# A change to a kernel

A Trainium2 kernel in raw Bass. Each change is traced through the code before it is run; then its result is given, and at the end why.

## The inputs

The reference program's inputs, by name, type and shape:

~~~text
x: float32 [1024, 512]
src: int32 [16384]
dst: int32 [16384]
edge_weight: float32 [16384]
L0_gnn_W: float32 [512, 512]
L0_gnn_bias: float32 [512]
L0_ffn_Wg: float32 [64, 512]
L0_ffn_bg: float32 [64]
L0_ffn_gamma: float32 [64, 512]
L0_ffn_beta: float32 [64, 512]
L0_ffn_W1: float32 [64, 512, 256]
L0_ffn_b1: float32 [64, 256]
L0_ffn_W3: float32 [64, 512, 256]
L0_ffn_b3: float32 [64, 256]
L0_ffn_W2: float32 [64, 256, 512]
L0_ffn_b2: float32 [64, 512]
L0_ffn_gs: float32 [512]
L0_ffn_bs: float32 [512]
L0_ffn_Ws1: float32 [512, 32]
L0_ffn_bs1: float32 [32]
L0_ffn_Ws3: float32 [512, 32]
L0_ffn_bs3: float32 [32]
L0_ffn_Ws2: float32 [32, 512]
L0_ffn_bs2: float32 [512]
~~~

## The kernel

This version passes the check below. Parts that the changes do not touch are left out, as marked.

~~~python
import numpy as np
import concourse.bass as bass
from concourse import mybir
from contextlib import ExitStack
N, D = 1024, 512
EDGES = 16384
EXPERTS, HID, HS = 64, 256, 32
EPS = 1e-5
P = 128
NB = N // P
DC = D // P
HC = HID // P
TILES = EDGES // P
WIN = 16
QUAD = 4
QUADS = TILES // QUAD
# ... lines 17 to 23 stand in the diff
LIST = 2 * N
CHUNKS = LIST // CAP
PAIRS = EXPERTS // 2
OVER = 2 * N // CAP
STEPS = N // P
REC = 2
RING = 8
SLOTS = RING // 2 + 2
XG, AHEAD = 4, 4
YS = 4
NOWHERE = 60000.0
def moe_gnn(nc, x, src, dst, ew, W, bias, Wg, bg, gamma, beta, W1, b1, W3, b3, W2, b2,
# ... lines 36 to 40 left out
    ds = bass.ds
    ctx = ExitStack()
    with ctx:
        def sb(name, shape, dt=f32):
            return ctx.enter_context(nc.sbuf_tensor(name, shape, dt))
        def sem(name):
            return ctx.enter_context(nc.semaphore(name))
        nx_rows = nc.dram_tensor("nx_rows", (N, D), f32).ap()
        slots = nc.dram_tensor("slots", (EXPERTS * LIST + P, REC), f32).ap()
        totals = nc.dram_tensor("totals", (2 * N, D), f32).ap()
        w13 = sb("w13", [P, RING, 2, DC, HID])
        w2 = sb("w2", [P, RING, HC, D])
        X = sb("X", [P, NB, D])
        A = sb("A", [P, (N + WIN) * 8])
        HW = sb("HW", [P, NB, D])
        GW = sb("GW", [P, DC, D])
        osl = sb("osl", [P, 2, 8, P])
        M = sb("M", [P, 2, QUAD, P])
        xh = sb("xh", [P, 2, D])
        xhT = sb("xhT", [P, 2, DC, P])
        AT = sb("AT", [P, 2, NB, P])
        eT = sb("eT", [P, 3, P])
        wrow = sb("wrow", [1, 2 * TILES + 2 * QUADS])
        neg_base = wrow[:, 0:TILES]
# ... lines 65 to 67 left out
        rounds_sb = sb("rounds_sb", [1, 2], i32)
        ident = sb("ident", [P, P])
        ones = sb("ones", [P, P])
        iota = sb("iota", [P, P])
# ... lines 72 to 76 left out
        gT = sb("gT", [P, DC, EXPERTS])
        bT = sb("bT", [P, DC, EXPERTS])
        b13T = sb("b13T", [P, 2, HC, EXPERTS])
# ... lines 80 to 83 left out
        raw_wg, raw_g, raw_b, raw_b13 = (w2[0:64, RING - 2 + i // 2, i % 2, :].rearrange("e (c d) -> e c d", c=DC) for i in range(4))
        edge_src, edge_dst = xhT[:, 0, 0, :].bitcast(i32), xhT[:, 0, 1, :].bitcast(i32)
        edge_w = xhT[:, 0, 2, :]
        d8 = xhT[:, 0, 3, :].bitcast(i32)
        shi = xhT[:, 1, 0, :].bitcast(i32)
        slo = xhT[:, 1, 1, :].bitcast(i32)
        key = xhT[:, 1, 2, :]
# ... lines 91 to 97 stand in the diff
        quad_max, sum_row = M[0:1, 1, 0, 0:QUADS], M[0:1, 1, 1, :]
        spread, over_most, reach, general = (M[0:1, 1, 2, i:i + 1] for i in range(4))
        reach_i = M[0:1, 1, 2, 4:5].bitcast(i32)
        biasB = M[:, 0, :, :].rearrange("p a b -> p (a b)")
        stackB = M[0:97, 1, :, :].rearrange("p a b -> p (a b)")
        route_buf = osl[:, :, :, :].rearrange("p a b c -> p (a b c)")
        nx = [route_buf[:, 512:1024], xh[:, 0, :]]
        tmp = route_buf[:, 1024:1536]
        nxT = [xhT[:, i, :, :] for i in range(2)]
# ... lines 107 to 118 left out
        before = GW[:, 0, 256:384]
        place = [a.rearrange("p (k n) -> p k n", k=2) for a in (GW[:, 0, 384:512], eT[:, 2, :])]
        value = [a.rearrange("p (k a e) -> p k a e", k=2, a=REC) for a in (
            route_buf[:, 256:512], eT[:, 0:2, :].rearrange("p a t -> p (a t)"))]
        other = route_buf[:, 1856:1920]
        shifted = stats[:, 0:NB * 2 * REC].rearrange("p (s k a) -> p s k a", k=2, a=REC)
        stackT = [GW[0:97, 2 + i // 4, 128 * (i % 4):128 * (i % 4) + 128] for i in range(NB)]
        SLOT_W = 2 * 2 * DC * HID
        SLOT = SLOT_W + 2 * HC * D
        in_A, in_HW, in_AT = A[:, 0:SLOT], HW[:, :, :].rearrange("p b d -> p (b d)"), AT[:, :, :, :].rearrange("p a k n -> p (a k n)")
        up_flat = [w13[:, 2 * v:2 * v + 2, :, :, :].rearrange("p e k c h -> p (e k c h)") for v in range(RING // 2)] + [
            in_A[:, 0:SLOT_W], in_HW]
        down_flat = [w2[:, 2 * v:2 * v + 2, :, :].rearrange("p e m d -> p (e m d)") for v in range(RING // 2)] + [
            in_A[:, SLOT_W:SLOT], in_AT]
        up_w = [a.rearrange("p (e k c h) -> p e k c h", e=2, k=2, c=DC) for a in up_flat]
        down_w = [a.rearrange("p (e m d) -> p e m d", e=2, m=HC) for a in down_flat]
        OS = PAIRS % SLOTS
        xg = [A[:, SLOT + 512 * i:SLOT + 512 * i + 512] for i in range(XG)]
        o = SLOT + 512 * XG
        TOK = A[:, o:o + PAIRS].bitcast(i32)
        DST = A[:, o + PAIRS:o + 2 * PAIRS].bitcast(i32)
# ... lines 140 to 152 left out
        first = tables[0:64, 2:4]
# ... lines 154 to 157 left out
        after = tables[0:64, 48:80]
# ... lines 159 to 173 left out
        rec = small[:, 192:192 + NB * 2 * REC].rearrange("p (s k a) -> p s k a", k=2, a=REC)
# ... lines 175 to 178 left out
        bank = [ctx.enter_context(nc.psum_tensor(f"bank{i}", [P, 512], f32)) for i in range(8)]
# ... lines 180 to 188 left out
        consts = sem("consts")
        sentinel_out = sem("sentinel_out")
# ... lines 191 to 194 left out
        edges_ready = sem("edges_ready")
        slo_ready, base_ready, base_ps = sem("slo_ready"), sem("base_ready"), sem("base_ps")
        raw_transposed = sem("raw_transposed")
# ... lines 198 to 203 left out
        xhT_ps = sem("xhT_ps")
        xhT_ready = sem("xhT_ready")
# ... lines 206 to 212 stand in the diff
        win_chain = sem("win_chain")
        at_ps = sem("at_ps")
# ... lines 215 to 251 left out
        W2v = W2.rearrange("e (p m) d -> p e (m d)", m=HC)
        block = ctx.enter_context(nc.Block())
        @block.sync
        def _(sp):
            edge_view = [a.rearrange("(t p) -> t p", p=P) for a in (dst, src, ew)]
            for to, a in zip((edge_dst, edge_src, edge_w), edge_view):
                sp.dma_start(to, a).then_inc(edges_in, 16)
# ... lines 259 to 265 left out
            for to, a in ((raw_wg, Wg), (raw_g, gamma), (raw_b, beta)):
                sp.dma_start(to, a.rearrange(v3, c=4)).then_inc(raw_in, 16)
            sp.dma_start(raw_b13[:, 0:2, :], b1.rearrange(v3, c=HC)).then_inc(raw_in, 16)
            sp.dma_start(raw_b13[:, 2:4, :], b3.rearrange(v3, c=HC)).then_inc(raw_in, 16)
# ... lines 270 to 272 left out
            sp.dma_start(bc[:, 64:96], bs1.partition_broadcast(P)).then_inc(small_in, 16)
            sp.dma_start(bc[:, 96:128], bs3.partition_broadcast(P)).then_inc(small_in, 16)
# ... lines 275 to 281 stand in the diff
                for k, W13v in enumerate((W1v, W3v)):
                    sp.dma_start(of_kind(up_flat[v], k), W13v[:, 2 * j:2 * j + 2, :]).then_inc(w13_in[v], 16)
            def load_down(j, v):
                sp.dma_start(down_flat[v].rearrange("p (e n) -> p e n", e=2), W2v[:, 2 * j:2 * j + 2, :]).then_inc(w2_in[v], 16)
            for v in range(RING // 2):
                if v == RING // 2 - 1:
                    sp.wait_ge(sentinel_out, 16)
                load_up(v, v)
                if v < RING // 2 - 1:
                    load_down(v, v)
            sp.wait_ge(edges_ready, 3)
            sp.dma_start(biasB, bias.partition_broadcast(P)).then_inc(late_in, 16)
            sp.dma_start(stackB[0:64, :], b2).then_inc(late_in, 16)
            sp.dma_start(stackB[64:96, :], Ws2).then_inc(late_in, 16)
            sp.dma_start(stackB[96:97, :], bs2.unsqueeze(0)).then_inc(late_in, 16)
            sp.wait_ge(raw_transposed, 2)
            load_down(RING // 2 - 1, RING // 2 - 1)
            lists = slots[0:EXPERTS * LIST, :].rearrange("(j h n) r -> j h (n r)", h=2, n=LIST)
            for s in range(NB):
                sp.wait_ge(nx_ready, s + 1)
                sp.dma_start(nx_rows[s * P:(s + 1) * P, :], nx[s % 2]).then_inc(nx_out[s % 2], 16)
                if s == NB - 4:
                    sp.wait_ge(at_ps, 2 * NB)
                    load_up(RING // 2, RING // 2)
                    load_down(RING // 2, RING // 2)
                if s == NB - 2:
                    for i in range(2):
                        sp.wait_ge(rec_out[i], 32 * ((DRAM_BLOCKS + 1 - i) // 2))
                    sp.dma_start(L, lists[:, :, 0:CAP * REC]).then_inc(list_in, 16)
                    sp.wait_ge(out_ps, NB)
                    load_up(RING // 2 + 1, RING // 2 + 1)
                    load_down(RING // 2 + 1, RING // 2 + 1)
            def load_over(t):
                at = sp.value_load(over_at[0:1, ds(t, 1)], min_val=0, max_val=EXPERTS * CHUNKS)
                sp.dma_start(over_list, slots[ds(at * CAP, P), :]).then_inc(over_in, 16)
            def load_over_up(t):
                e = sp.value_load(over_expert[0:1, ds(t, 1)], min_val=0, max_val=EXPERTS - 1)
                for k, W13v in enumerate((W1v, W3v)):
                    sp.dma_start(of_kind(up_flat[OS], k)[:, 0, :], W13v[:, ds(e, 1), :].rearrange("p a n -> p (a n)")).then_inc(w13_in[OS], 16)
            def load_over_down(t):
                e = sp.value_load(over_expert[0:1, ds(t, 1)], min_val=0, max_val=EXPERTS - 1)
                sp.dma_start(down_flat[OS].rearrange("p (e n) -> p e n", e=2)[:, 0, :],
                             W2v[:, ds(e, 1), :].rearrange("p a n -> p (a n)")).then_inc(w2_in[OS], 16)
# ... lines 325 to 340 left out
            R2 = sp.value_load(rounds_sb[0:1, 1:2], min_val=1, max_val=OVER)
# ... lines 342 to 361 left out
        def _(pool):
            g = nc.gpsimd
            g.memset(ones[:, :], 1.0).then_inc(consts, 1)
            pool.wait_ge(consts, 1)
            g.affine_select(out=ident[:, :], in_=ones[:, :], pattern=[[-1, P]], compare_op=ALU.is_equal,
                            fill=0.0, base=0, channel_multiplier=1).then_inc(consts, 1)
            g.iota(iota[:, :], pattern=[[1, P]], base=0, channel_multiplier=0,
                   allow_small_or_imprecise_dtypes=True).then_inc(consts, 1)
            g.iota(spare[:, :], pattern=[[1, 1]], base=N, channel_multiplier=1,
                   allow_small_or_imprecise_dtypes=True).then_inc(consts, 1)
            g.memset(mhalf[:, :], -0.5).then_inc(consts, 1)
            g.iota(rec[:, :, :, 0], pattern=[[P, NB], [0, 2]], base=0, channel_multiplier=1,
# ... lines 374 to 380 stand in the diff
                ins.then_inc(pool_chain, 1)
                pool.wait_ge(pool_chain, pool_n[0])
            def inverse_deviations(blocks, n):
                pool.wait_ge(stats_ready, n)
                c = slice(blocks[0], blocks[-1] + 1)
# ... lines 386 to 395 stand in the diff
                    if not first or h >= 2:
                        pool.wait_ge(m_pool, (half + (h - 1)) * 2)
                        hold(pool)
                    g.tensor_copy(keyw[h % 2], eT[:, 0:3:2, ds(j * 32 + 8 * h, 8)]).then_inc(key_copied, 1)
                    pool.wait_ge(key_copied, half + (h + 1))
                    for q in (2 * h, 2 * h + 1):
                        if first and q in (5, 7):
                            b = q - 3
                            inverse_deviations(range(b, b + 2), b // 2 + 2)
                        if not first or q >= 4:
                            pool.wait_ge(quad_done[q % 2], half + (q // 2 - 1))
                            hold(pool)
                        for k in range(pool_tiles(q, first)):
                            t = (q % 2) * QUAD + k
                            ins = g.tensor_scalar(Mq[q % 4][:, k, :], iota[:, :], keyw[h % 2][:, 0, t:t + 1], keyw[h % 2][:, 1, t:t + 1],
                                                  ALU.is_equal, ALU.mult)
                        ins.then_inc(m_pool, 1)
            pair(0, 0, True)
# ... lines 414 to 419 stand in the diff
                    hold(pool)
                    with pool.Fori(0, NB // 2) as j:
                        pair(r, j, False)
            pool.wait_ge(a_chain, R1 * QUADS + 4)
            hold(pool)
            pool.wait_ge(ws_in, 64)
            for c in range(DC):
                ins = g.tensor_scalar(Wsb[:, c, :], Ws[:, c, :], gs4[:, 1, c:c + 1], None, ALU.mult)
            ins.then_inc(wsb_ready, 1)
            pool.wait_ge(wsb_ready, 1)
            for c in range(DC):
                ins = g.tensor_scalar(Ws[:, c, :], Ws[:, c, :], gs4[:, 0, c:c + 1], None, ALU.mult)
            ins.then_inc(wsb_ready, 1)
            def scatter_records(s):
                pool.wait_ge(rec_ready, s + 1)
                if s == 0:
                    pool.wait_ge(sentinel_out, 16)
                    pool.wait_ge(consts, 8)
                for k in range(2):
                    g.indirect_dma_start(slots, bass.IndirectOffsetOnAxis(ap=slot[:, s, k:k + 1], axis=0),
                                         rec[:, s, k, :], None).then_inc(rec_out[s % 2], 16)
            pool.wait_ge(edges_ready, 3)
            link(g.affine_select(out=before, in_=ones[:, :], pattern=[[1, P]], compare_op=ALU.is_gt,
                                 fill=0.0, base=0, channel_multiplier=-1))
            pool.wait_ge(consts, 8)
            link(g.tensor_scalar(shifted, rec, NOWHERE, None, ALU.subtract))
            def deviations(s):
                pool.wait_ge(mv1_ready, s + 1)
                g.tensor_scalar(ve[:, s, 0:1], mv1[:, s, 1:2], 1.0 + EPS, EPS * EPS, ALU.mult, ALU.add)
                link(g.tensor_scalar(ve[:, s, 1:2], mv1[:, s, 1:2], EPS, None, ALU.add))
                link(g.tensor_tensor(rs[:, s, :], ve[:, s, :], mhalf[:, :], ALU.pow))
                g.tensor_scalar(nm[:, s:s + 1], mv1[:, s, 0:1], rs[:, s, 0:1], -1.0, ALU.mult, ALU.mult).then_inc(nm_ready, 1)
                link(g.tensor_tensor(ratio[:, s:s + 1], ve[:, s, 0:1], rs[:, s, 0:1], ALU.mult))
                g.tensor_tensor(ratio[:, s:s + 1], ratio[:, s:s + 1], rs[:, s, 1:2], ALU.mult).then_inc(ratio_ready, 1)
            def values(t):
# ... lines 455 to 458 left out
                g.tensor_tensor(value[i], oh[i].unsqueeze(2).broadcast_to([P, 2, REC, 64]),
                                shifted[:, t, :, :].unsqueeze(3).broadcast_to([P, 2, REC, 64]), ALU.mult).then_inc(value_ready, 1)
# ... lines 461 to 483 left out
            def gather(index, b):
                g.indirect_dma_start(xg[b], None, nx_rows, bass.IndirectOffsetOnAxis(ap=index, axis=0),
                                     bounds_check=N - 1, oob_is_err=False).then_inc(xg_in[b], 16)
            def scatter(index, b):
                g.indirect_dma_start(totals, bass.IndirectOffsetOnAxis(ap=index, axis=0), ysb[b], None,
                                     bounds_check=2 * N - 1, oob_is_err=False).then_inc(y_out[b], 16)
# ... lines 490 to 508 left out
            R2 = pool.value_load(rounds_sb[0:1, 1:2], min_val=1, max_val=OVER)
# ... lines 510 to 514 left out
                    pool.wait_ge(y_ready, t + (PAIRS + 1))
                    hold(pool)
                    scatter(over_idx[:, 1:2], 0)
# ... lines 518 to 532 stand in the diff
            def pair(j, first, last):
                half = j * 4
                for u in range(2):
                    if u:
# ... lines 537 to 559 stand in the diff
                        for h in range(4):
                            one_hots((r * (NB // 2) + j) * 4, j, h, False)
            def copy_a(s):
                if s >= 2:
                    act.wait_ge(out_ps, s - 1)
                for k in range(2):
                    act.wait_ge(at_ps, 2 * s + k + 1)
                    a.copy(AT[:, s % 2, 4 * k:4 * k + 4, :].rearrange("p k n -> p (k n)"),
                           bank[k][:, :]).then_inc(at_ready, 1)
            copy_a(0)
            for s in range(NB + 2):
                if s + 1 < NB:
                    copy_a(s + 1)
                if s == 0:
                    act.wait_ge(raw_transposed, 1)
                    a.copy(R[:, :, 0:64], bank[6][:, 0:256].rearrange("p (c e) -> p c e", c=DC)).then_inc(raw_evac, 1)
                    a.copy(gT[:, :, :].rearrange("p c e -> p (c e)"), bank[6][:, 256:512]).then_inc(raw_evac, 1)
                    act.wait_ge(raw_transposed, 2)
                    a.copy(bT[:, :, :].rearrange("p c e -> p (c e)"), bank[7][:, 0:256]).then_inc(raw_evac, 1)
                    a.copy(b13T[:, :, :, :].rearrange("p a m e -> p (a m e)"), bank[7][:, 256:512]).then_inc(raw_evac, 1)
                if s >= 2:
                    act.wait_ge(vr_ready, s - 1)
                    a.activation(er[:, 0:64], er[:, 0:64], ACT.Exp, scale=-1.0).then_inc(er_ready, 1)
                    act.wait_ge(vs_ready, s - 1)
                    a.activation(er[:, 64:96], er[:, 64:96], ACT.Exp, scale=-1.0).then_inc(es_ready, 1)
                if 1 <= s <= NB:
# ... lines 586 to 590 left out
                    a.activation(nx[t % 2], X[:, t, :], ACT.Identity, scale=rs[:, t, 0:1], bias=nm[:, t:t + 1]).then_inc(nx_ready, 1)
# ... lines 592 to 594 left out
                    a.copy(nxT[t % 2].rearrange("p c n -> p (c n)"), bank[6][:, :]).then_inc(nxT_ready, 1)
            def hidden(j, b):
                act.wait_ge(h_ps, j + 1)
                a.copy(hraw[b], bank[2 + b][:, :]).then_inc(h_copied, 1)
            def silu(j, b, column):
                act.wait_ge(hT_ps, j + 1)
                for m in range(HC):
                    for h in range(2):
                        ins = a.activation(sl[b][:, m, CAP * h:CAP * h + CAP],
                                           bank[4][:, m * P + CAP * h:m * P + CAP * h + CAP], ACT.Silu,
                                           bias=b13T[:, 0, m, column(h)])
                ins.then_inc(sl_ready, 1)
            def result(j, b, i):
                act.wait_ge(y_ps, j + 1)
                a.copy(ysb[i], bank[6 + b][:, :]).then_inc(y_ready, 1)
# ... lines 610 to 643 left out
        def _(dve):
# ... lines 645 to 654 left out
            def need(*marks):
                dve.wait_ge(dve_chain, max(marks))
            def mean_and_variance(blocks):
# ... lines 658 to 661 left out
                need(c_st)
# ... lines 663 to 665 left out
            v.memset(A[:, 0:A_DVE], 0.0).then_inc(a_chain, 2)
# ... lines 667 to 670 left out
            need(c_d8)
            mark(v.tensor_reduce(mn, d8, AX, ALU.min))
            mark(v.tensor_reduce(mx, d8, AX, ALU.max))
            need(c_hi)
            mark(v.tensor_tensor(key, d8, shi, ALU.add))
            need(c_lo)
            v.tensor_scalar(slof, slo, -1.0, None, ALU.mult).then_inc(edge_prepped, 1)
            for b in range(2, 4):
                c_clear = mark(v.memset(bank[b][:, 0:QW], 0.0))
# ... lines 680 to 682 left out
            of_quad = lambda a: a.unsqueeze(2).broadcast_to([1, QUADS, QUAD])
            mn_row, mx_row = lohi[:, 0, :], lohi[:, 1, :]
            c_row = mark(v.tensor_copy(lohi.rearrange("a b t -> a (b t)"), bank[1][0:1, 0:2 * P]))
            v.tensor_copy(eT[:, :, :].rearrange("p a t -> p (a t)"), bank[0][:, 0:3 * P]).then_inc(slo_ready, 1)
# ... lines 687 to 692 stand in the diff
            c_min = mark(v.tensor_reduce(quad_min, by_quad(mn_row), AX, ALU.min))
            c_max = mark(v.tensor_reduce(quad_max, by_quad(mx_row), AX, ALU.max))
            c_spr = mark(v.tensor_tensor(spread_row, mx_row, mn_row, ALU.subtract))
            need(c_min)
            c_over = mark(v.tensor_tensor(by_quad(over_row), by_quad(mn_row), of_quad(quad_min), ALU.subtract))
            need(c_max)
            c_sum = mark(v.tensor_tensor(quad_max, quad_max, quad_min, ALU.subtract))
            need(c_spr)
            c_s = mark(v.tensor_reduce(spread, spread_row, AX, ALU.max))
            need(c_over)
            c_o = mark(v.tensor_reduce(over_most, over_row, AX, ALU.max))
            need(c_sum)
            mark(v.tensor_reduce(reach, quad_max, AX, ALU.max))
            need(c_s, c_o)
            link(v.tensor_scalar(general, spread, float(TW), None, ALU.is_ge))
            link(v.scalar_tensor_tensor(general, over_most, float(QW - TW), general, ALU.is_gt, ALU.max))
            v.scalar_tensor_tensor(neg_base, over_row, general, mn_row, ALU.mult, ALU.subtract).then_inc(base_ready, 1)
            c_at = mark(v.tensor_scalar(quad_at, quad_min, float(TOP), None, ALU.min))
            c_re = mark(v.tensor_tensor(reach_i, reach, general, ALU.mult))
            need(c_at)
            dve.wait_ge(base_ready, 1)
            c_t = mark(v.scalar_tensor_tensor(by_quad(sum_row), by_quad(neg_base), -1.0, of_quad(quad_at), ALU.mult, ALU.subtract))
            need(c_re)
            link(v.tensor_scalar(reach_i, reach_i, 7, None, ALU.arith_shift_right))
            mark(v.tensor_scalar(rounds_sb[0:1, 0:1], reach_i, 1.0, None, ALU.add))
# ... lines 718 to 727 stand in the diff
                at = dve.value_load(quad_at[0:1, ds(j * 8 + q, 1)], min_val=0, max_val=TOP)
                to = A[:, ds(at, QW)]
                dve.wait_ge(a_chain, done * 2 + (q + 4))
                if not start:
# ... lines 732 to 742 stand in the diff
                    b = j * 2 + u
                    for k in range(pool_tiles(q, with_x and first), QUAD):
                        t = j * 32 + (QUAD * q + k)
                        ins = v.tensor_scalar(Mq[q % 4][:, k, :], iota[:, :], eT[:, 0, ds(t, 1)], eT[:, 2, ds(t, 1)],
# ... lines 747 to 763 stand in the diff
                    if with_x and first and q in (5, 6):
                        dve.wait_ge(rstd_ready, 3)
                        standard_rows(q - 3, q - 5)
                    if with_x and not first and not last and q % 4 == 1:
                        dve.wait_ge(rstd_ready, 5)
                        dve.wait_ge(xhT_ps, b + 1)
                        standard_rows(b + 2, u)
            def all_pairs(r, with_x):
                sum_pair(r, 0, with_x, True)
                with dve.Fori(1, NB // 2 - 1) as j:
                    sum_pair(r, j, with_x, False)
                sum_pair(r, NB // 2 - 1, with_x, False, True)
# ... lines 776 to 781 stand in the diff
                    w = dve.snap(r * 6)
                    v.tensor_scalar(eT[:, 0, :], eT[:, 0, :], float(P), None, ALU.subtract).then_inc(win_chain, 1)
                    v.tensor_scalar(neg_base, neg_base, float(TW), None, ALU.subtract).then_inc(win_chain, 1)
# ... lines 785 to 788 left out
                    v.scalar_tensor_tensor(by_quad(sum_row), by_quad(neg_base), -1.0, of_quad(quad_at),
                                           ALU.mult, ALU.subtract).then_inc(win_chain, 1)
                    dve.wait_ge(win_chain, w - 1)
                    v.tensor_scalar(tile_at, sum_row, float(QW - TW), None, ALU.min).then_inc(win_chain, 1)
# ... lines 793 to 795 left out
            dve.wait_ge(a_chain, R1 * QUADS + 4)
            dve.wait_ge(hw_ps, NB)
            link(v.memset(list_bank[:, 0:64], 0.0))
            v.memset(C, 0.0).then_inc(edges_ready, 1)
            dve.wait_ge(edges_ready, 2)
            for i in range(2):
                ins = v.memset(stack[i][:, 96:97], 1.0)
            ins.then_inc(edges_ready, 1)
# ... lines 804 to 812 left out
            def route(t):
# ... lines 814 to 816 left out
                link(v.scalar_tensor_tensor(vr[:, 0:64], route_bank[t][:, 0:64], ratio[:, t:t + 1], bc[:, 0:64], ALU.mult, ALU.add))
# ... lines 818 to 836 left out
                v.tensor_scalar(share[:, t, :], m8[:, 0:2], rsum, None, ALU.mult).then_inc(share_ready, 1)
# ... lines 838 to 840 left out
            def rank(t):
                i = t % 2
                dve.wait_ge(rank_ps, t + 1)
                for k in range(2):
                    c_pos = mark(v.tensor_tensor_reduce(out=picked[:, k, :], in0=oh[i][:, k, :], in1=rank_bank[:, P:P + 64],
                                                        scale=1.0, scalar=0.0, op0=ALU.mult, op1=ALU.add,
# ... lines 847 to 850 left out
                if t >= DRAM_BLOCKS:
                    v.tensor_tensor(place[i], iota[:, 0:64].unsqueeze(1).broadcast_to([P, 2, 64]),
                                    pos.unsqueeze(2).broadcast_to([P, 2, 64]), ALU.is_equal).then_inc(place_ready, 1)
                v.tensor_tensor(C, C, Mk[i], ALU.add).then_inc(c_ready, 1)
                v.scalar_tensor_tensor(slot[:, t, :], idf[i], float(LIST), pos, ALU.mult, ALU.add).then_inc(rec_ready, 1)
# ... lines 856 to 888 left out
            def over_table():
# ... lines 890 to 898 left out
                v.tensor_tensor(chunk, chunk, inside, ALU.mult).then_inc(chunk_ready, 1)
            def over_experts():
# ... lines 901 to 903 left out
                v.tensor_scalar(over_expert[0:1, :], over_expert[0:1, :], float(EXPERTS - 1), None, ALU.min).then_inc(tokens_ready, 1)
# ... lines 905 to 908 left out
            def rows(j, b):
                dve.wait_ge(xe_ps, j + 1)
                tokens = bank[b][:, :].rearrange("p (c h t) -> p c h t", c=DC, h=2)
                to = xe[b].rearrange("p c (h t) -> p c h t", h=2)
                link(v.tensor_tensor(to, tokens, gT[:, :, 2 * j:2 * j + 2].unsqueeze(3).broadcast_to([P, DC, 2, CAP]), ALU.mult))
                v.tensor_tensor(to, to, bT[:, :, 2 * j:2 * j + 2].unsqueeze(3).broadcast_to([P, DC, 2, CAP]), ALU.add).then_inc(xe_ready, 1)
# ... lines 915 to 939 left out
            to = xe[0].rearrange("p c (h t) -> p c h t", h=2)
# ... lines 941 to 974 left out
            R2 = dve.value_load(rounds_sb[0:1, 1:2], min_val=1, max_val=OVER)
# ... lines 976 to 984 left out
            for s in range(NB):
                dve.wait_ge(back_in[s], 16)
                link(v.scalar_tensor_tensor(X[:, s, :], back[s][:, 0, :], share[:, s, 1:2], X[:, s, :], ALU.mult, ALU.add))
                v.scalar_tensor_tensor(X[:, s, :], back[s][:, 1, :], share[:, s, 0:1], X[:, s, :], ALU.mult, ALU.add).then_inc(x_final, 1)
        @block.tensor
        def _(pe):
            t = nc.tensor
            pe.wait_ge(consts, 5)
            def keep_busy(spare_bank, n):
                for i in range(n):
                    t.transpose(spare_bank[:, (i % DC) * P:(i % DC + 1) * P], ident[:, :], ident[:, :])
            keep_busy(bank[7], 14)
            pe.wait_ge(edge_prepped, 1)
            t.transpose(bank[0][:, 0:P], key, ident[:, :])
            t.transpose(bank[0][:, P:2 * P], slof, ident[:, :])
# ... lines 1000 to 1006 stand in the diff
                    ins = t.transpose(bank[4 + u][:, c * P:(c + 1) * P], xh[:, u, c:c + DC * (P - 1) + 1:DC], ident[:, :])
                ins.then_inc(xhT_ps, 1)
            def x_product(g, u):
                pe.wait_ge(gw_in, 16)
                pe.wait_ge(xhT_ready, g + 1)
# ... lines 1012 to 1027 stand in the diff
                for u in range(2):
                    if with_x and not (first and u == 0):
                        x_product(j * 2 + u, u)
# ... lines 1031 to 1041 stand in the diff
                        for k in range(QUAD):
                            ins = t.matmul(bank[q % 4][:, ds(at[k], TW)], osl[:, (q // 2) % 2, (q % 2) * QUAD + k, :],
                                           Mq[q % 4][:, k, :], start=False, stop=(k == QUAD - 1), skip_group_check=True)
                        ins.then_inc(quad_done[q % 2], 1)
            pair(0, 0, True, first=True)
            with pe.Fori(1, NB // 2 - 1) as j:
                pair(0, j, True)
            pair(0, NB // 2 - 1, True, last=True)
# ... lines 1050 to 1068 stand in the diff
                    hold(pe)
                    with pe.Fori(0, NB // 2) as j:
                        pair(r, j, False)
            pe.wait_ge(a_chain, R1 * QUADS + 4)
            hold(pe)
            A3 = A[:, :].rearrange("p (n s) -> p n s", s=8)
# ... lines 1075 to 1099 left out
            def route(b):
                pe.wait_ge(nxT_ready, b + 1)
                if b == 0:
                    pe.wait_ge(edges_ready, 3)
# ... lines 1104 to 1110 left out
            def rank(b):
# ... lines 1112 to 1117 left out
                t.matmul(rank_bank[:, P:P + 64], ones[:, :], C, start=False, stop=True).then_inc(rank_ps, 1)
# ... lines 1119 to 1128 left out
            def transpose_list():
                pe.wait_ge(list_in, 16)
                for a in range(REC):
                    t.matmul(list_bank[:, PAIRS * a:PAIRS * a + PAIRS], Lflat[:, a:a + REC * (P - 1) + 1:REC], ident[0:PAIRS, 0:PAIRS],
# ... lines 1133 to 1139 left out
            def shared(b):
# ... lines 1141 to 1144 left out
                    pe.wait_ge(vs_ready, NB - 1)
                if b >= LATE:
# ... lines 1147 to 1152 stand in the diff
                for c in range(DC):
                    ins = t.matmul(bank[7][:, 0:64], ones[:, :], Wsb[:, c, :], start=(c == 0), stop=(c == DC - 1))
# ... lines 1155 to 1190 left out
            t.matmul(list_bank[0:64, 128:129], C, ones[:, 0:1], start=True, stop=True).then_inc(count_ps, 1)
# ... lines 1192 to 1195 left out
            def up(b, v, first=False):
                for c in range(DC):
                    if first and c == DC // 2:
# ... lines 1199 to 1207 left out
            def over_down(j, b):
                pe.wait_ge(hT_ready, j + 1)
                for m in range(HC):
                    ins = t.matmul(bank[6 + b][:, :], hT[b][:, m, :], down_w[OS][:, 0, m, :], start=(m == 0), stop=(m == HC - 1))
                ins.then_inc(y_ps, 1)
            def turn_hidden(j, b):
                pe.wait_ge(h_copied, j + 1)
                for i in range(2 * HC):
                    at = HID * (i // HC) + i % HC
                    ins = t.transpose(bank[4][:, i * P:(i + 1) * P], hraw[b][:, at:at + HC * (P - 1) + 1:HC], ident[:, :])
                ins.then_inc(hT_ps, 1)
            def down(j, b, v):
                pe.wait_ge(hT_ready, j + 1)
                for m in range(HC):
                    for h in range(2):
                        ins = t.matmul(bank[6 + b][CAP * h:CAP * h + CAP, :], hT[b][:, m, CAP * h:CAP * h + CAP],
                                       down_w[v][:, h, m, :], start=(m == 0), stop=(m == HC - 1))
                ins.then_inc(y_ps, 1)
            def down_of(j):
                if j >= 2:
                    pe.wait_ge(y_ready, j - 1)
                pe.wait_ge(w2_in[j % SLOTS], 16 * (j // SLOTS + 1) if j < PAIRS else 16 * (PAIRS // SLOTS) + 16)
                if j < PAIRS:
                    down(j, j % 2, j % SLOTS)
# ... lines 1232 to 1238 stand in the diff
            pe.wait_ge(z_added, 3)
            t.matmul(bank[5][0:64, 0:1], before[0:64, 0:64], extra, start=True, stop=True)
            t.matmul(bank[5][0:64, 1:2], ones[0:64, 0:64], extra, start=True, stop=True).then_inc(first_ps, 1)
            for j in range(PAIRS + 1):
# ... lines 1243 to 1254 left out
                if j == PAIRS:
                    pe.wait_ge(z_added, NB)
                    keep_busy(bank[5], 8)
# ... lines 1258 to 1264 left out
                if j == 0:
                    pe.wait_ge(chunk_ready, 1)
                    t.matmul(bank[5][0:1, 2:2 + OVER], ones[0:64, 0:1], chunk, start=True, stop=True).then_inc(chunk_ps, 1)
# ... lines 1268 to 1317 left out
~~~

## The check

Each version is built for the chip and then run in the instruction-level simulator with its race detector on. The run must end, and the outputs must be finite and agree with the reference within bounds. A version can fail by a data race, a semaphore race, a deadlock, NaN or inf, wrong values, a read of memory that it has not written, or a refusal by the build. The simulator fills memory that was never written with NaN and refuses most reads of bytes that still belong to an earlier tile. The race detector takes semaphore waits and drains, with what follows from them, as order. Queue order serves between TensorE's matmuls and transposes, except in the row-tile case below; on another engine it does not order a compute instruction's write after an earlier compute instruction's read, whatever the distance. It also counts as data races, when nothing orders them, two engines on one PSUM bank and 32-partition quadrant, reads included; two matmuls from different row tiles of one tiling mode into one bank and quadrant; and two Pool instructions in which different Q7 cores both read or both write the same 16 partitions, the cores being counted from each operand's start partition. A wait on an engine's compute instruction covers its earlier compute instructions. Most reads of SBUF or PSUM bytes last written under another tensor's name are refused, padding included.

## Change 1, to the kernel above

~~~diff
--- before.py
+++ after.py
@@ -17,7 +17,9 @@
 SPAN = 48
 TW, QW = WIN * 8, SPAN * 8
 TOP = (N + WIN) * 8 - QW
-A_DVE, A_POOL = 2400, 5300
+A_DVE = 2400
+SENT, SENT_W = 5, 410
+OSL_A = 6
 def pool_tiles(q, first):
     return 2 if q % QUAD and not (first and q < QUAD) else 1
 CAP = 64
@@ -91,7 +93,7 @@
         slof = xhT[:, 1, 3, :]
         Ws = R[:, :, 64:128]
         Wsb = eT[:, 0:2, :].rearrange("p a n -> p (a n)").rearrange("p (c n) -> p c n", c=DC)
-        sentinel = w13[:, RING - 2:RING, :, :, :].rearrange("p e k c h -> p (e k c h)")[:, 0:(EXPERTS * LIST + P) * REC // P]
+        sentinel = w13[:, RING - 2:RING, :, :, :].rearrange("p e k c h -> p (e k c h)")[:, 0:SENT_W]
         Mq = [M[:, 0, :, :], M[:, 1, :, :], AT[:, 0, 0:4, :], AT[:, 0, 4:8, :]]
         lohi = M[0:1, 0, 0:2, :]
         over_row, spread_row = M[0:1, 0, 2, :], M[0:1, 0, 3, :]
@@ -206,7 +208,7 @@
         hw_ps = sem("hw_ps")
         hw_ready = sem("hw_ready")
         key_copied, osl_chain, m_pool = sem("key_copied"), sem("osl_chain"), sem("m_pool")
-        osl_ready = sem("osl_ready")
+        osl_ready, osl_pair = sem("osl_ready"), sem("osl_pair")
         m_ready = sem("m_ready")
         quad_done = [sem("first_quad_done"), sem("second_quad_done")]
         a_chain, zeroed = sem("a_chain"), sem("zeroed")
@@ -275,7 +277,8 @@
             sp.dma_start(Ws[:, :, 0:32], Ws1.rearrange("(p c) n -> p c n", c=DC)).then_inc(ws_in, 16)
             sp.dma_start(Ws[:, :, 32:64], Ws3.rearrange("(p c) n -> p c n", c=DC)).then_inc(ws_in, 16)
             sp.wait_ge(consts, 8)
-            sp.dma_start(slots.rearrange("(p n) r -> p (n r)", p=P), sentinel).then_inc(sentinel_out, 16)
+            sp.dma_start(slots.rearrange("(p s n) r -> p s (n r)", p=P, s=SENT),
+                         sentinel.unsqueeze(1).broadcast_to([P, SENT, SENT_W])).then_inc(sentinel_out, 16)
             def of_kind(a, k):
                 return a.rearrange("p (e k n) -> p e k n", e=2, k=2)[:, :, k, :]
             def load_up(j, v):
@@ -374,7 +377,7 @@
                    allow_small_or_imprecise_dtypes=True).then_inc(consts, 1)
             g.iota(rec[:, :, :, 1], pattern=[[P, NB], [N, 2]], base=0, channel_multiplier=1,
                    allow_small_or_imprecise_dtypes=True).then_inc(consts, 1)
-            g.memset(A[:, A_DVE:A_POOL], 0.0).then_inc(a_chain, 1)
+            g.memset(sentinel, NOWHERE).then_inc(consts, 1)
             pool_n = [0]
             def link(ins):
                 pool_n[0] += 1
@@ -386,10 +389,8 @@
                 link(g.tensor_scalar(var_eps[:, c], mv[:, c, 1], EPS, None, ALU.add))
                 g.tensor_tensor(rstd[:, c], var_eps[:, c], mhalf[:, 0:1].broadcast_to([P, len(blocks)]), ALU.pow).then_inc(rstd_ready, 1)
             inverse_deviations(range(0, 1), 1)
-            g.memset(sentinel, NOWHERE).then_inc(consts, 1)
             inverse_deviations(range(1, 2), 2)
             pool.wait_ge(edges_ready, 1)
-            R1 = pool.value_load(rounds_sb[0:1, 0:1], min_val=1, max_val=N // WIN)
             def pair(r, j, first):
                 half = (r * (NB // 2) + j) * 4
                 for h in range(4):
@@ -414,6 +415,7 @@
             inverse_deviations(range(6, NB), 5)
             with pool.Fori(1, NB // 2) as j:
                 pair(0, j, False)
+            R1 = pool.value_load(rounds_sb[0:1, 0:1], min_val=1, max_val=N // WIN)
             with pool.If(R1 > 1):
                 with pool.Fori(1, R1) as r:
                     pool.wait_ge(win_chain, r * 6)
@@ -518,15 +520,18 @@
         @block.scalar
         def _(act):
             a = nc.scalar
-            a.memzero(A[:, A_POOL:]).then_inc(a_chain, 1)
+            a.memzero(A[:, A_DVE:]).then_inc(a_chain, 2)
             def one_hots(half, j, h, first):
                 if not first or h >= 2:
                     act.wait_ge(quad_done[1], half + (h - 1))
-                for k in range(8):
+                for k in range(OSL_A):
                     ins = a.activation(osl[:, h % 2, k, :], iota[:, :], ACT.Abs, bias=eT[:, 1, ds(j * 32 + 8 * h + k, 1)])
                 ins.then_inc(osl_chain, 1)
                 act.wait_ge(osl_chain, half + (h + 1))
-                a.activation(osl[:, h % 2, :, :], osl[:, h % 2, :, :], ACT.Relu, scale=-1.0, bias=1.0).then_inc(osl_ready, 1)
+                a.activation(osl[:, h % 2, 0:OSL_A, :], osl[:, h % 2, 0:OSL_A, :], ACT.Relu, scale=-1.0, bias=1.0).then_inc(osl_ready, 1)
+            def x_transposed(g, u):
+                act.wait_ge(xhT_ps, g + 1)
+                a.copy(xhT[:, u, :, :].rearrange("p c n -> p (c n)"), bank[4 + u][:, :]).then_inc(xhT_ready, 1)
             def x_times_w(g, u):
                 act.wait_ge(hw_ps, g + 1)
                 a.copy(HW[:, ds(g, 1), :].rearrange("p a n -> p (a n)"), bank[6 + u][:, :]).then_inc(hw_ready, 1)
@@ -537,23 +542,24 @@
                         one_hots(half, j, 2, False)
                     one_hots(half, j, 2 * u + 1, first)
                     x_times_w(j * 2 + u, u)
+                    if not (last and u):
+                        x_transposed(j * 2 + u + 1, 1 - u)
                 if not last:
                     one_hots(half + 4, j + 1, 0, False)
             act.wait_ge(slo_ready, 1)
-            for k in range(8):
+            for k in range(OSL_A):
                 ins = a.activation(osl[:, 0, k, :], iota[:, :], ACT.Abs, bias=eT[:, 1, k:k + 1])
-                if k == 3:
-                    act.wait_ge(xhT_ps, 1)
-                    a.copy(xhT[:, 0, :, :].rearrange("p c n -> p (c n)"), bank[4][:, :]).then_inc(xhT_ready, 1)
+                if k == 2:
+                    x_transposed(0, 0)
             ins.then_inc(osl_chain, 1)
             act.wait_ge(osl_chain, 1)
-            a.activation(osl[:, 0, :, :], osl[:, 0, :, :], ACT.Relu, scale=-1.0, bias=1.0).then_inc(osl_ready, 1)
-            act.wait_ge(edges_ready, 1)
-            R1 = act.value_load(rounds_sb[0:1, 0:1], min_val=1, max_val=N // WIN)
+            a.activation(osl[:, 0, 0:OSL_A, :], osl[:, 0, 0:OSL_A, :], ACT.Relu, scale=-1.0, bias=1.0).then_inc(osl_ready, 1)
             pair(0, True, False)
             with act.Fori(1, NB // 2 - 1) as j:
                 pair(j, False, False)
             pair(NB // 2 - 1, False, True)
+            act.wait_ge(edges_ready, 1)
+            R1 = act.value_load(rounds_sb[0:1, 0:1], min_val=1, max_val=N // WIN)
             with act.If(R1 > 1):
                 with act.Fori(1, R1) as r:
                     with act.Fori(0, NB // 2) as j:
@@ -687,6 +693,10 @@
             def standard_rows(b, u):
                 v.tensor_scalar(xh[:, u, :], X[:, ds(b, 1), :].rearrange("p a n -> p (a n)"),
                                 mv[:, ds(b, 1), 0], rstd[:, ds(b, 1)], ALU.subtract, ALU.mult).then_inc(xh_ready, 1)
+            def low_pair(j, h):
+                v.scalar_tensor_tensor(osl[:, h % 2, OSL_A:8, :], iota[:, :].unsqueeze(1).broadcast_to([P, 8 - OSL_A, P]), -1.0,
+                                       eT[:, 1, ds(j * 32 + 8 * h + OSL_A, 8 - OSL_A)].unsqueeze(2).broadcast_to([P, 8 - OSL_A, P]),
+                                       ALU.mult, ALU.is_equal).then_inc(osl_pair, 1)
             dve.wait_ge(rstd_ready, 1)
             standard_rows(0, 0)
             need(c_row)
@@ -718,10 +728,14 @@
             link(v.tensor_scalar(tile_at, sum_row, float(QW - TW), None, ALU.min))
             mean_and_variance(range(1, 2))
             dve.wait_ge(slo_ready, 1)
+            need(c_clear)
+            v.memset(bank[0][:, 0:QW], 0.0).then_inc(zeroed, 1)
+            for h in range(2):
+                low_pair(0, h)
             dve.wait_ge(base_ps, 1)
             v.tensor_tensor(eT[:, 0, :], eT[:, 0, :], bank[1][:, 384:512], ALU.add).then_inc(edges_ready, 1)
+            v.memset(bank[1][:, 0:QW], 0.0).then_inc(zeroed, 3)
             dve.wait_ge(edges_ready, 1)
-            R1 = dve.value_load(rounds_sb[0:1, 0:1], min_val=1, max_val=N // WIN)
             BEHIND = 3
             def sums(r, j, q, start=False):
                 done = dve.snap((r * (NB // 2) + j) * 4)
@@ -732,11 +746,6 @@
                     v.memset(bank[(q - 1) % 4][:, 0:QW], 0.0).then_inc(zeroed, 1)
                 dve.wait_ge(quad_done[q % 2], done + (q // 2 + 1))
                 v.tensor_tensor(to, to, bank[q % 4][:, 0:QW], ALU.add).then_inc(a_chain, 1)
-            def transposed_rows(b, u):
-                dve.wait_ge(xhT_ps, b + 1)
-                if not isinstance(b, int) or b > 1:
-                    dve.wait_ge(hw_ps, b - 1)
-                v.tensor_copy(xhT[:, u, :, :].rearrange("p c n -> p (c n)"), bank[4 + u][:, :]).then_inc(xhT_ready, 1)
             def sum_pair(r, j, with_x, first, last=False):
                 for q in range(8):
                     u = q // 4
@@ -747,17 +756,14 @@
                                               ALU.is_equal, ALU.mult)
                     ins.then_inc(m_ready, 1)
                     if with_x and first and q == 0:
-                        need(c_clear)
-                        v.memset(bank[0][:, 0:QW], 0.0).then_inc(zeroed, 1)
-                        v.memset(bank[1][:, 0:QW], 0.0).then_inc(zeroed, 3)
                         dve.wait_ge(rstd_ready, 2)
                         standard_rows(1, 1)
                     if q >= BEHIND:
                         sums(r, j, q - BEHIND, with_x and first and q == BEHIND)
                     elif not first:
                         sums(r, j - 1, q - BEHIND + 8)
-                    if with_x and q % 4 == 3 and not (last and u):
-                        transposed_rows(b + 1, 1 - u)
+                    if q % 2 == 0 and not (with_x and first and q < 4):
+                        low_pair(j, q // 2)
                     if with_x and first and q in (3, 4, 6):
                         c = {3: 2, 4: 4, 6: 6}[q]
                         mean_and_variance(range(c, c + 2))
@@ -776,6 +782,7 @@
                 for q in range(8 - BEHIND, 8):
                     sums(r, NB // 2 - 1, q)
             all_pairs(0, True)
+            R1 = dve.value_load(rounds_sb[0:1, 0:1], min_val=1, max_val=N // WIN)
             more = dve.snap(R1)
             with dve.If(more > 1):
                 with dve.Fori(1, R1) as r:
@@ -1000,7 +1007,7 @@
             t.transpose(bank[0][:, 2 * P:3 * P], edge_w, ident[:, :])
             t.matmul(bank[1][0:1, 0:P], mn, ident[:, :], start=True, stop=True)
             t.matmul(bank[1][0:1, P:2 * P], mx, ident[:, :], start=True, stop=True).then_inc(edges_transposed, 1)
-            keep_busy(bank[7], 6)
+            keep_busy(bank[7], 8)
             def x_rows(g, u):
                 pe.wait_ge(xh_ready, g + 1)
                 for c in range(DC):
@@ -1012,16 +1019,15 @@
                 if not isinstance(g, int) or g > 1:
                     pe.wait_ge(hw_ready, g - 1)
                 for c in range(DC):
+                    if isinstance(g, int) and g == 0 and c == DC // 2:
+                        pe.wait_ge(base_ready, 1)
+                        t.matmul(bank[1][:, 384:512], ones[0:1, :], neg_base, start=True, stop=True).then_inc(base_ps, 1)
                     ins = t.matmul(bank[6 + u][:, :], xhT[:, u, c, :], GW[:, c, :], start=(c == 0), stop=(c == DC - 1))
                 ins.then_inc(hw_ps, 1)
             x_rows(0, 0)
-            keep_busy(bank[7], 4)
-            pe.wait_ge(base_ready, 1)
-            t.matmul(bank[1][:, 384:512], ones[0:1, :], neg_base, start=True, stop=True).then_inc(base_ps, 1)
             x_product(0, 0)
             x_rows(1, 1)
             pe.wait_ge(edges_ready, 1)
-            R1 = pe.value_load(rounds_sb[0:1, 0:1], min_val=1, max_val=N // WIN)
             def pair(r, j, with_x, first=False, last=False):
                 half = pe.snap((r * (NB // 2) + j) * 4)
                 quad = pe.snap(half * 2)
@@ -1031,11 +1037,12 @@
                         if not (last and u):
                             x_rows(j * 2 + u + 1, 1 - u)
                     for q in range(4 * u, 4 * u + 4):
-                        if q % 2 == 0:
-                            pe.wait_ge(osl_ready, half + (q // 2 + 1))
                         _, at = nc.values_load_multi_w_load_instructions(
                             tile_at[0:1, ds(j * 32 + QUAD * q, QUAD)], engines=[mybir.EngineType.PE],
                             min_val=0, max_val=QW - TW, skip_runtime_bounds_check_because="DVE bounded them by min, and a tile's window starts after its quad's")
+                        if q % 2 == 0:
+                            pe.wait_ge(osl_ready, half + (q // 2 + 1))
+                            pe.wait_ge(osl_pair, half + (q // 2 + 1))
                         pe.wait_ge(m_pool, quad + (q + 1))
                         pe.wait_ge(m_ready, quad + (q + 1))
                         pe.wait_ge(zeroed, quad + (q + 1))
@@ -1050,19 +1057,16 @@
             pe.wait_ge(raw_in, 80)
             pe.wait_ge(hw_ready, NB)
             id64 = ident[0:64, 0:64]
-            for i, raw in enumerate((raw_wg, raw_g, raw_b)):
-                flat = raw.rearrange("e c d -> e (c d)")
-                for c in range(DC):
-                    ins = t.transpose(bank[6 + i // 2][:, (i % 2) * 256 + 64 * c:(i % 2) * 256 + 64 * c + 64],
-                                      flat[:, c:c + DC * (P - 1) + 1:DC], id64)
-                if i == 1:
-                    ins.then_inc(raw_transposed, 1)
-            for i in range(2):
-                flat = raw_b13[:, HC * i:HC * i + HC, :].rearrange("e c d -> e (c d)")
-                for m in range(HC):
-                    c = HC * i + m
-                    ins = t.transpose(bank[7][:, 256 + 64 * c:320 + 64 * c], flat[:, m:m + HC * (P - 1) + 1:HC], id64)
-            ins.then_inc(raw_transposed, 1)
+            def gate_rows(rows, to):
+                for i, flat in enumerate(rows):
+                    n = flat.shape[1] // P
+                    for c in range(n):
+                        ins = t.transpose(to[:, 64 * n * i + 64 * c:64 * n * i + 64 * c + 64], flat[:, c:c + n * (P - 1) + 1:n], id64)
+                return ins
+            wg_g = [raw.rearrange("e c d -> e (c d)") for raw in (raw_wg, raw_g)]
+            b_b13 = [raw.rearrange("e c d -> e (c d)") for raw in (raw_b, raw_b13[:, 0:HC, :], raw_b13[:, HC:2 * HC, :])]
+            gate_rows(wg_g, bank[6]).then_inc(raw_transposed, 1)
+            R1 = pe.value_load(rounds_sb[0:1, 0:1], min_val=1, max_val=N // WIN)
             with pe.If(R1 > 1):
                 with pe.Fori(1, R1) as r:
                     pe.wait_ge(win_chain, r * 6)
@@ -1147,6 +1151,8 @@
                     pe.wait_ge(z_added, b)
                 t.matmul(z_bank[b][:, :], stackT[b], stackB, start=True, stop=True).then_inc(z_ps, 1)
             transpose_a(0)
+            gate_rows(b_b13[0:1], bank[7])
+            gate_rows(b_b13[1:3], bank[7][:, 256:512]).then_inc(raw_transposed, 1)
             def shared_bias():
                 pe.wait_ge(wsb_ready, 1)
                 pe.wait_ge(raw_evac, 4)
@@ -1232,7 +1238,7 @@
                 else:
                     over_down(j, j % 2)
             pe.wait_ge(vs_ready, NB)
-            keep_busy(bank[0], 20)
+            keep_busy(bank[0], 28)
             pe.wait_ge(xg_in[0], 16)
             turn_rows(0, 0)
             pe.wait_ge(extra_ready, 1)
~~~

### Trace

1. Hunks in order.
 - Constants: `A_POOL` goes; `SENT, SENT_W = 5, 410` and `OSL_A = 6` arrive.
 - `sentinel` shrinks to 410 columns of `w13`. New semaphore `osl_pair`.
 - SP: the sentinel DMA gets a repeated source.
 - Pool: the sentinel memset replaces the `A` memset; the `R1` load moves past round 0.
 - ACT: `memzero(A[:, A_DVE:])` with `a_chain` +2; one-hots only for k 0..5; `x_transposed` arrives; `edges_ready` wait and `R1` load move later.
 - DVE: `low_pair` writes `osl[:, h % 2, 6:8]`; bank 0/1 memsets move earlier; `transposed_rows` goes; `R1` load moves later.
 - PE: keep_busy counts change; the base matmul moves into `x_product(0, 0)`; `tile_at` loads precede the osl waits; gate transposes split; `R1` load moves later.

2. Zeroing of A. Width is (1024+16)*8 = 8320. DVE clears 0:2400 with +2, ACT clears 2400:8320 with +2. The first `sums` waits `done * 2 + (q + 4)` = 4, which needs both engines. `R1*QUADS+4` keeps its total.

3. Sentinel. Rows 64*2048+128 = 131200; /128 = 1025; /5 = 205; times REC 2 = 410 = `SENT_W`. All 410 columns are memset under the `w13` name. `consts` increments are ones, ident, iota, spare, mhalf, two rec iotas, sentinel: 8, matching `sp.wait_ge(consts, 8)`. Only the DMA source repeats, which the Trainium skill's DMA page allows. The later `load_up` over these bytes still waits `sentinel_out`.

4. Moved Pool memset: does `mhalf` stay ordered for the pow? `link` on `var_eps` waits `pool_chain`, and that wait covers earlier Pool instructions, mhalf among them.

5. Moved `R1` loads. `rounds_sb[0:1, 0:1]` is written by DVE before `edges_ready` reaches 1. Pool, PE and DVE keep their early wait of 1; ACT now waits directly before its load. `rounds_sb` is its own tensor, so round 0's writes into `M` do not touch it. Printed round-0 code uses literal r=0.

6. ACT loses the early `edges_ready` wait: what did it cover? `one_hots(0,0,1)` reads `eT[:,1]`, covered by `slo_ready`. It writes `osl[:,1,0:6]`; no printed early user of those bytes exists. Alias lines 107-118 are not shown. `x_times_w(0,0)` waits `hw_ps`.

7. `x_transposed(1,1)` overwrites `xhT[:,1]`, which holds shi, slo, key and slof. DVE's last reads precede `edge_prepped`; PE waits for it, transposes key and slof, and later does `x_rows(1,1)`. ACT waits `xhT_ps` 2, covering all of these.

8. The removed `hw_ps` wait guarded `xhT[:,u]` against PE's read two blocks back. For block g+1 it needed hw_ps >= g. ACT calls `x_times_w(g,u)` first, which waits g+1. First trip g=0: 1 against 0. Middle g=3: 4 against 3. Last g=6: 7 against 6.

9. Banks 4/5: `x_rows(g+1)` overwrites the bank of block g-1. PE is past `x_product(g)`, which waits `xhT_ready` g+1, so the copies of blocks 0..g have ended. ACT is now the only incrementer of `xhT_ready`, in order.

10. The removed DVE `xhT_ps` wait may have ordered `standard_rows(2,0)` (q=5) and `(3,1)` (q=6) after PE read xh. At q=3, `sums(0)` waits `quad_done`, and those matmuls follow `x_rows(0,0)` and `x_rows(1,1)` on PE, so the wait covers them. In later pairs the line `dve.wait_ge(xhT_ps, b + 1)` stands.

11. `low_pair` values and operands. `(iota * -1) == eT[:,1]`, with `eT[:,1]` holding -slo: 1 exactly where iota equals slo, and -0 compares equal to 0. This equals Relu(1-|iota+eT|) on integers. Shapes are [P,2,P] on all three operands, all SBUF starting at partition 0. `iota` is ready because DVE consumed PE results that followed `consts` 5; eT is covered by `slo_ready`.

12. `low_pair` reuse. Pair 0: h=0,1 before the loop; h=2 at q=4 follows `sums(1)`, whose `quad_done` covers quads 0,1; h=3 at q=6 follows `sums(3)`. Middle pair: q=0 follows the earlier pair's quad 5, q=2 its quad 7, q=4 quad 1, q=6 quad 3. Each is exactly the last reader of that half. In a later round's first pair q=0 and q=2 run no `sums`, but the tail `range(8 - BEHIND, 8)` has finished quads 5..7.

13. Counts and progress. Each pair adds four to `osl_pair`; PE waits `half + (q // 2 + 1)`. Pair 0 needs 1,2 (before the loop), then 3,4. Quad 2 in a middle pair needs DVE past the earlier pair's quad 7, which PE has issued already. DVE's q=4 needs only quad 1.

14. ACT against PE. Pair 0: quads 0..3 need osl_ready 2, given before any quad wait. `x_product(1,1)` needs xhT_ready 2, after `x_rows(1,1)`, whose xh is made at DVE q=0. `x_rows(2,0)` needs `standard_rows(2,0)` at q=5, which needs only quads 0..2. Middle pair: `x_transposed(2j+2,0)` needs rows 2j+2 from DVE q=1 of that pair. The last pair skips the final copy. No cycle forms.

15. Early memsets. Bank 0 was last read by the eT copy, waited through `slo_ready`. Bank 1's memset follows `base_ps` and touches 0:384, while the eT add reads 384:512. `zeroed` becomes 1 then 4, as before. The base matmul's start flag clears bank 1's bits before the quads run; overwriting zeros or adding to them gives the same sum.

16. Base matmul inside `x_product(0,0)`: it writes bank 1 while the open group is in bank 6, so by the Trainium skill's PSUM page the flags do not meet. `base_ready` depends on nothing later on PE.

17. Earlier `tile_at` load: PE has passed `edges_ready` 1 in round 0, or `win_chain` r*6 later.

18. Gate rows. bank 6 gets 256*i+64c, bank 7 0:256 from raw_b, then 256+128i+64c: the old columns. raw_b and raw_b13 sit in w2 slot 7; SP reloads after `raw_transposed` 2, raised after the last read. ACT reads bank 7 after 2, and `shared_bias` waits `raw_evac` 4. Whether the unprinted A-transposing lines touch bank 7 is not visible; `copy_a` reads only banks 0 and 1.

19. Could delaying the second increment block? SP then holds `load_down(3,3)` and the nx stores, none needed by `transpose_a(0)` in the printed lines. ACT's `copy_a(1)` already preceded its raw waits.

20. Weighing: no fault followed. The riskiest new access is DVE's write into `osl[:, h % 2, 6:8]` while PE reads that buffer. `dve.wait_ge(quad_done[q % 2], done + (q // 2 + 1))` closes it on the exact quad. The residue is unprinted aliases and transposes. The forecast is a pass.

Verdict before the run: it passes the check (chance of passing: 85 in 100).

### Result

The version passed the check. It also gave the right result on a Trainium2 chip.

## Why change 1 passed

A near version failed with a data race:

~~~text
RaceCondition: Single-core race (core 0)
WRITE(w2) without proper synchronization with prior op READ(w2) which is PE instruction #245, but this WRITE is only synchronized with PE instructions through #232. The current op is SDMA packets on HWDGE queue of SP (qSPDynamicHW) engines 0,1,2,3,4,5,6,7,8,9,10,11,12,13,14,15 (#37 on engine 0).
Prior Instruction I-6623 :  PE Matmult out=[dt.float32@bank7_set+256:[[512, 128], [1, 64]]] in=[dt.float32@ident_set:[[128, 64], [1, 64]], dt.float32@w2_set+7680:[[8192, 64], [2, 128]]] start_tensor_calc=True stop_tensor_calc=True is_transpose=True tile_size=(64, 128) tile_position=(0, 0) 
[cut]
~~~

From that version to this one:

~~~diff
--- before.py
+++ after.py
@@ -1067,10 +1067,4 @@
             b_b13 = [raw.rearrange("e c d -> e (c d)") for raw in (raw_b, raw_b13[:, 0:HC, :], raw_b13[:, HC:2 * HC, :])]
             gate_rows(wg_g, bank[6]).then_inc(raw_transposed, 1)
-            for i in range(2):
-                flat = raw_b13[:, HC * i:HC * i + HC, :].rearrange("e c d -> e (c d)")
-                for m in range(HC):
-                    c = HC * i + m
-                    ins = t.transpose(bank[7][:, 256 + 64 * c:320 + 64 * c], flat[:, m:m + HC * (P - 1) + 1:HC], id64)
-            ins.then_inc(raw_transposed, 1)
             R1 = pe.value_load(rounds_sb[0:1, 0:1], min_val=1, max_val=N // WIN)
             with pe.If(R1 > 1):
~~~

The easiest place to break is the split of the gate transposes. `raw_b` and `raw_b13` lie in the last slot of `w2`, and SP overwrites it with `load_down(RING // 2 - 1, RING // 2 - 1)` after `sp.wait_ge(raw_transposed, 2)`. That wait protects the slot only if the second increment comes after PE's last read there. It does: `gate_rows(wg_g, bank[6])` gives 1, and `gate_rows(b_b13[1:3], bank[7][:, 256:512]).then_inc(raw_transposed, 1)`, after the `raw_b` transposes, gives 2.

The near version kept the old loop over `raw_b13` as well, with its `ins.then_inc(raw_transposed, 1)`. The count reached 2 there, while the later `gate_rows` calls still had to read the slot.

The message fits. PE #245 reads `w2_set+7680` into `bank7_set+256`. Slot 7 starts at 7 * 1024 = 7168, so 7680 is `raw_b13`. The SP write is ordered only through #232, likely the old loop's last transpose. Removing the loop makes 2 mean the last read.

The deciding rule comes from the code and the check: a wait orders only what precedes the increment that meets it.

The trace in hindsight. The forecast was right. Step 18 decided it: "SP reloads after `raw_transposed` 2, raised after the last read." The near version's race is what happens when that is untrue. The columns recount as well: 256i+64c in bank 6; in bank 7, 64c, then 256+128i+64c.

Step 18 left open whether unprinted A-transposing lines touch bank 7, and step 6 whether unprinted aliases matter. Step 19 reasoned from printed lines only. The passing run shows no race or deadlock there in the simulator, and the chip run separately gave the right result. Neither run prints those lines.

To carry over. When reads that release a buffer are moved later, count every increment of the releasing semaphore and check that the value the overwriting DMA waits for is reached only after the last moved read; a leftover early increment frees the buffer too soon.
